# A change to a kernel

A Trainium2 kernel in raw Bass. Each change is traced through the code before it is run; then its result is given, and at the end why.

## The inputs

From the reference program:

~~~python
kernel_name = 'mk_gnn_ffn_d2_gnn_r32_ca5d2a'
~~~

The reference program's inputs, by name, type and shape:

~~~text
x: float32 [3125, 256]
src: int32 [50000]
dst: int32 [50000]
edge_weight: float32 [50000]
L0_gnn_weight: float32 [256, 256]
L0_ffn_router_w: float32 [8, 256]
L0_ffn_w1: float32 [8, 682, 256]
L0_ffn_w2: float32 [8, 256, 682]
L0_ffn_w3: float32 [8, 682, 256]
L1_gnn_W: float32 [256, 256]
L1_gnn_b: float32 [256]
L1_ffn_gamma: float32 [256]
L1_ffn_beta: float32 [256]
L1_ffn_Wr: float32 [256, 8]
L1_ffn_br: float32 [8]
L1_ffn_W1: float32 [8, 256, 512]
L1_ffn_b1: float32 [8, 512]
L1_ffn_W2: float32 [8, 512, 256]
L1_ffn_b2: float32 [8, 256]
~~~

## The kernel

This version passes the check below. Parts that the changes do not touch are left out, as marked.

~~~python
import concourse.bass as bass
from concourse import mybir
from contextlib import ExitStack
FP32 = mybir.dt.float32
FP16 = mybir.dt.float16
BF16 = mybir.dt.bfloat16
I32 = mybir.dt.int32
ALU = mybir.AluOpType
ACT = mybir.ActivationFunctionType
AX = mybir.AxisListType
P = 128
NODES, C = 3125, 256
EDGES = 50000
NT = 26
FULL = NODES // P
REST = NODES - FULL * P
ROWS = NT * P
NB = FULL + 1
EC = 392
ELAST = EDGES - (P - 1) * EC
PADKEY = NT * P
NCH = 416
RANK_AT = 6
GU = 16
HT = NCH // GU
CP = 176
SLOTS = P * NCH
# ... lines 28 to 32 left out
H0C = 6
H0R = H0 - 5 * P
H1 = 512
TT = 56
TP = 4
# ... lines 38 to 45 stand in the diff
CLAMPED = "table() limits the offsets to those of the last tile or expert before they are stored"
class Chain:
    def __init__(self, eng, sem):
        self.eng, self.sem, self.n, self.i, self.per, self.start = eng, sem, 0, None, 0, 0
    def __call__(self, ins, wait=True):
        ins.then_inc(self.sem, 1)
        self.n += 1
        if wait:
            self.sync()
    def at(self):
        if self.i is None:
            return self.n
        return self.i * self.per + (self.start + self.n)
    def sync(self, lag=0):
        self.eng.wait_ge(self.sem, self.at() - lag)
    def loop(self, count, per, body, lo=0, at_block=False):
        if lo == 0:
            body(0)
            lo = 1
        entry = self.n
        with (whole_block if at_block else plain_loop)(self.eng, lo, count) as i:
            self.n, self.i, self.per, self.start = 0, i, per, entry - lo * per
            body(i)
            assert self.n == per, (self.n, per)
            self.i, self.n = None, entry + (count - lo) * per
def after(eng, sem, value):
    if isinstance(value, int) and value <= 0:
        return
    eng.wait_ge(sem, value)
def whole_block(eng, lo, count):
    return eng.bass.Fori(lo, count, engines=bass.OrderedEngineSet([eng.engine]), head_slot={eng.engine: 0})
def turns(eng, count, body, peel=1, at_block=False):
    for i in range(peel):
        body(i)
    with (whole_block if at_block else plain_loop)(eng, peel, count) as i:
        body(i)
def plain_loop(eng, lo, count):
    return eng.Fori(lo, count)
def gnn_moe_program(nc, x_in, src, dst, edge_weight, w_gnn0, router0, w1_0, w2_0, w3_0,
                    w_gnn1, b_gnn1, gamma, beta, wr1, br1, w1_1, b1_1, w2_1, b2_1, out):
    ctx = ExitStack()
    with ctx:
        def sb(name, shape, dt=FP32):
            return ctx.enter_context(nc.sbuf_tensor(name, shape, dt))
        def sem(name):
            return ctx.enter_context(nc.semaphore(name))
# ... lines 92 to 96 left out
        xn_t = dram("xn_t", (ROWS, C))
        sorted_t = [dram("sorted0_t", (SLOTS, 3)), dram("sorted1_t", (SLOTS + NCH, 2))]
        kept_t = dram("kept_t", (P, 4 * EC))
        y_t = [dram("y0_t", (TT * P, C)), dram("y1_t", (TT * P, C))]
        tables = [support_t, u1_t, u2_t]
        X = sb("X", [P, NT * C])
        A = sb("A", [P, NT * C])
        W = sb("W", [P, 34112])
        S = sb("S", [P, 6 * C])
        iota_f = sb("iota_f", [P, P])
        ident = sb("ident", [P, P])
        below = sb("below", [P, P])
        ones = sb("ones", [P, P])
        iota_h = sb("iota_h", [P, NCH], FP16)
        pcol = sb("pcol", [P, 1])
        low_s = [sb("low0", [P, NCH]), sb("low1", [P, NCH])]
        idx_s = [sb("idx0", [P, NCH], I32), sb("idx1", [P, NCH], I32)]
        wgt_s = sb("wgt_s", [P, NCH])
        goff_sb = sb("goff_sb", [33, NCH + 2], I32)
        goff = [goff_sb[0:1, :], goff_sb[32:33, :]]
        dinv = sb("dinv", [P, NT])
        dinv2 = sb("dinv2", [P, NT])
        mv = sb("mv", [P, NT, 2])
# ... lines 120 to 127 stand in the diff
        def slots(area, at):
            return area[:, at:at + TP * C].rearrange("p (s c) -> p s c", s=TP)
        ot = slots(S, 0)
        exp_out = slots(S, 0)
        def earr(k):
            return X[:, k * EC:(k + 1) * EC]
        key_f, low_f, oth_f, wh_f, wm_f, wl_f, lane_f, chunk_f, pos_f, t1_f, t2_f = [earr(k) for k in range(11)]
        key_i, oth_i, t1_i, t2_i = [earr(k).bitcast(I32) for k in range(11, 15)]
        w_f = earr(15)
        assert 16 * EC <= NT * C
        words0 = X[:, 11 * EC:11 * EC + 3 * CP].rearrange("p (t w) -> p t w", w=3)
        back0 = X[:, 0:3 * NCH].rearrange("p (t w) -> p t w", w=3)
        behind0 = X[0:NB, 6 * EC:6 * EC + NCH]
        K0 = GU * C + 4 * P
        kept = X[:, K0:K0 + 4 * EC]
        words1 = kept[:, 0:2 * EC].rearrange("p (t w) -> p t w", w=2)
        place1 = kept[:, 2 * EC:3 * EC].bitcast(I32)
        key1 = kept[:, 3 * EC:4 * EC]
        ta1, tb1, pos1 = [S[:, k * EC:(k + 1) * EC] for k in range(3)]
        behind1 = S[0:NB, 0:NCH]
        oc = A[:, 0:SU * NCH // 2].bitcast(BF16).rearrange("p (s n) -> p s n", s=SU)
        LO = SU * NCH // 2
# ... lines 150 to 154 left out
        ZW = NCH // 4
# ... lines 156 to 164 left out
        rwT = sb("rwT", [P, 2, E8])
# ... lines 166 to 183 left out
        rows1 = wslice(GU * C)
        oh1 = wslice(4 * P)
        rows0 = X[:, 0:GU * C]
        oh0 = X[:, GU * C:GU * C + 4 * P]
        hop_rows = [r.rearrange("p (g c) -> p g c", g=GU) for r in (rows0, rows1, rows1)]
# ... lines 189 to 194 left out
        inv_tile = [S[:, INV + k * NB * TT // 2:INV + (k + 1) * NB * TT // 2].bitcast(FP16).rearrange("p (t n) -> p t n", t=NB)
                    for k in range(2)]
        xs = A[:, 0:2 * C].rearrange("p (s c) -> p s c", s=2)
# ... lines 198 to 202 left out
        yg = A[:, 0:2 * TP * C].rearrange("p (s k c) -> p s k c", s=TP, k=2)
        keptA = A[:, 3412:3412 + 4 * EC]
        words1A = keptA[:, 0:2 * EC].rearrange("p (t w) -> p t w", w=2)
        place1A = keptA[:, 2 * EC:3 * EC].bitcast(I32)
        key1A = keptA[:, 3 * EC:4 * EC]
        back1 = A[:, 5000:5000 + 2 * NCH].rearrange("p (t w) -> p t w", w=2)
# ... lines 209 to 223 left out
        gate = sb("gate", [P, 2, NT])
        gath_i = sb("gath_i", [P, 2, NT], I32)
        token_of = sb("token_of", [P, TT], I32)
        eoff = sb("eoff", [1, TT], I32)
# ... lines 228 to 231 left out
        i1 = small[:, 128:154].bitcast(I32)
        i2 = small[:, 160:186].bitcast(I32)
        est = S[0:1, 0:TT]
        ecount = S[0:1, TT:2 * TT]
        const_ready = sem("const_ready")
        dve_step = sem("dve_step")
        act_step = sem("act_step")
        pool_step = sem("pool_step")
        x_half_loaded = [sem(f"x_half{h}_loaded") for h in range(2)]
        wg0_loaded = sem("wg0_loaded")
# ... lines 242 to 248 stand in the diff
        xn_stored = [[sem(f"xn{m}_stored{h}") for h in range(2)] for m in range(2)]
        token_onehots = sem("token_onehots")
        token_mm = sem("token_mm")
        token_ready = sem("token_ready")
# ... lines 253 to 261 left out
        small_mm_out = sem("small_mm_out")
        x_reloaded = sem("x_reloaded")
        hops_added = [sem(f"hop{h}_added") for h in range(3)]
        hops_mm = [sem(f"hop{h}_mm") for h in range(3)]
# ... lines 266 to 272 stand in the diff
        sort_weighted = sem("sort_weighted")
        sort_mm = sem("sort_mm")
        sort_ready = [sem(f"sort{k}_ready") for k in range(2)]
        proj = [{n: sem(f"proj{k}_{n}") for n in ("xn", "tr", "xt", "mm", "ev")} for k in range(4)]
# ... lines 277 to 282 left out
        ffn = [{n: sem(f"ffn{m}_{n}") for n in ("tx", "fT", "h", "act", "hh", "th", "hT", "y", "ys", "bias")} for m in range(2)]
        xs_loaded = [[sem(f"xs{m}_loaded{s}") for s in range(2)] for m in range(2)]
        ys_stored = [[sem(f"ys{m}_stored{s}") for s in range(2)] for m in range(2)]
        y_gathered = [[sem(f"y{m}_gathered{s}") for s in range(TP)] for m in range(2)]
        comb_used = [sem(f"comb{m}_used") for m in range(2)]
# ... lines 288 to 290 left out
        def tile(ap3, t):
            if isinstance(t, int):
                return ap3[:, t, :]
            return ap3[:, bass.ds(t, 1), :].rearrange("p a c -> p (a c)")
        def col(ap2, t):
            return ap2[:, bass.ds(t, 1)] if not isinstance(t, int) else ap2[:, t:t + 1]
        def stores_of(h):
            return 16 * (FT + (1 if h < TR // 2 else 0))
        ON_DVE, ON_PE = (mybir.EngineType.DVE,), (mybir.EngineType.PE,)
        def in_registers(engine, row, lo, n, most):
            part = row[0:1, lo:lo + n] if isinstance(lo, int) else row[0:1, bass.ds(lo, n)]
# ... lines 302 to 307 stand in the diff
        @block.sync
        def _(sp):
            def load_x(to):
                sp.dma_start(to[:, 0:NI, :], x_in[0:NI * P, :].rearrange("(t p) c -> p t c", p=P)).then_inc(x_half_loaded[0], 16)
# ... lines 312 to 319 left out
            for k in range(2):
                w = 3 - k
                sp.dma_start(sorted_t[k][0:SLOTS, :].rearrange("(p n) w -> p (n w)", p=P).rearrange("p (n m) -> p n m", m=ZW),
                             zero.rearrange("p (a m) -> p a m", a=1).to_broadcast([P, 4 * w, ZW])
                             ).then_inc(sorted_zeroed, 16)
            def store_tiles(table, from_slots, ready, done):
                rows = table.rearrange("(t p) c -> p t c", p=P)
                def turn(i, halves=2):
                    for h in range(halves):
                        q = TP * i + 2 * h
                        sp.wait_ge(ready, q + 2)
                        sp.nop(nofuse=True)
                        sp.dma_start(rows[:, q:q + 2, :] if isinstance(q, int) else rows[:, bass.ds(q, 2), :],
                                     from_slots[:, 2 * h:2 * h + 2, :]).then_inc(done[h], 16)
# ... lines 334 to 341 stand in the diff
            load_edges(sp, place1, dst, edges_loaded[1])
            load_edges(sp, ta1.bitcast(I32), src, edges_loaded[1])
            sp.wait_ge(ranked[1], 1)
            sp.dma_start(kept_t, kept).then_inc(kept_stored, 16)
            sp.wait_ge(kept_stored, 16)
            sp.wait_ge(hops_added[0], NCH)
# ... lines 348 to 351 left out
            def mixture(m):
                yr = y_t[m].rearrange("(t p) c -> t p c", p=P)
                def store(q, s):
                    sp.wait_ge(ffn[m]["ys"], q + 1)
                    sp.nop(nofuse=True)
                    row = yr[q, :, :] if isinstance(q, int) else yr[bass.ds(q, 1), :, :].rearrange("t p c -> (t p) c")
                    sp.dma_start(row, ys[:, s, :]).then_inc(ys_stored[m][s], 16)
                with sp.Fori(0, TT // 2) as i:
                    for s in range(2):
# ... lines 361 to 368 stand in the diff
            sp.dma_start(bg, b_gnn1.rearrange("(a n) -> a n", a=1).to_broadcast([P, C])).then_inc(gnn1_loaded, 16)
            for k in range(2):
                sp.dma_start(gamT[:, k:k + 1], gamma[k * P:(k + 1) * P].rearrange("(p a) -> p a", a=1)).then_inc(gnn1_loaded, 16)
                sp.dma_start(betT[:, k:k + 1], beta[k * P:(k + 1) * P].rearrange("(p a) -> p a", a=1)).then_inc(gnn1_loaded, 16)
            sp.dma_start(wr_s, wr1.rearrange("(k p) e -> p k e", p=P)).then_inc(gnn1_loaded, 16)
            sp.dma_start(br_s, br1.rearrange("(a n) -> a n", a=1).to_broadcast([P, E8])).then_inc(gnn1_loaded, 16)
            for h in (1, 2):
                for half in range(2):
                    sp.wait_ge(hop_start[h], half + 1)
                    sp.dma_start(tables[h].rearrange("(t p) c -> p t c", p=P)[:, half * NI:(half + 1) * NI, :],
                                 a3[:, half * NI:(half + 1) * NI, :]).then_inc(hop_table[h], 16)
                if h == 1:
                    W1v = W1b.rearrange("p (e k n) -> p e k n", e=E8, k=2)
                    W2v = W2b.rearrange("p (e k n) -> p e k n", e=E8, k=4)
                    for e in range(E8):
                        sp.wait_ge(hops_mm[1], (e + 1) * (NCH // (E8 + 2)))
# ... lines 385 to 388 left out
            store_tiles(xn_t, xn[3], proj[3]["xn"], xn_stored[1])
            mixture(1)
            assert FT * TP == FULL
            for i in range(FT):
                sp.wait_ge(comb_used[1], TP * (i + 1))
                sp.dma_start(out[TP * i * P:TP * (i + 1) * P, :].rearrange("(t p) c -> p t c", p=P),
                             x3[:, TP * i:TP * (i + 1), :]).then_inc(out_done, 16)
            sp.wait_ge(comb_used[1], NT)
            sp.dma_start(out[FULL * P:NODES, :], x3[0:REST, FULL, :]).then_inc(out_done, 16)
            sp.wait_ge(out_done, 16 * (FT + 1))
            sp.wait_ge(sorted_zeroed, 32)
            for s in range(2):
                sp.wait_ge(support_out[s], stores_of(s))
                for m in range(2):
                    sp.wait_ge(ys_stored[m][s], 16 * TT // 2)
                    sp.wait_ge(xn_stored[m][s], stores_of(s))
            for h in (1, 2):
                sp.wait_ge(hop_table[h], 32)
        @block.gpsimd
        def _(pool):
# ... lines 409 to 498 stand in the diff
            pool.wait_ge(hop_table[1], 32)
            hop(1)
            pool.wait_ge(hop_table[2], 32)
            hop(2)
# ... lines 503 to 505 left out
        def _(pe):
            def project(k, rhs, n):
                sm = proj[k]
                def product(q, s):
                    pe.wait_ge(sm["xt"], q + 1)
                    after(pe, sm["ev"], q - (TP - 1))
# ... lines 512 to 515 left out
                def turn(i, tiles=TP):
                    for s in range(tiles):
                        q = TP * i + s
                        pe.wait_ge(sm["xn"], q + 1)
                        after(pe, sm["xt"], q - (TP - 1))
                        for b in range(2):
                            last = nc.tensor.transpose(ps[:, s, b * P:(b + 1) * P], xn[k][:, s, b * P:(b + 1) * P], ident[:, :])
                        last.then_inc(sm["tr"], 1)
                    if not (isinstance(i, int) and i == 0):
                        for s in range(TP):
                            product(TP * (i - 1) + s, s)
                turns(pe, FT, turn, peel=2)
                turn(FT, TR)
                for s in range(TR):
                    product(TP * FT + s, s)
# ... lines 531 to 534 left out
            def buckets_behind(k, below_t):
                pe.wait_ge(small_mm_in, k)
                nc.tensor.matmul(ps[0:33, 7, 64:64 + NCH], ones[0:NB, 0:33], below_t, start=True, stop=True).then_inc(small_mm_out, 1)
            def invert(m):
                for k in range(2):
                    pe.wait_ge(token_onehots, 2 * m + k + 1)
                    for t in range(NB):
                        last = nc.tensor.matmul(ps[:, 6, 0:TT], inv_lane[k][:, t, :], inv_tile[k][:, t, :],
                                                start=(k == 0 and t == 0), stop=(k == 1 and t == NB - 1), skip_group_check=True)
                    last.then_inc(token_mm, 1)
            def prep(e):
                for w in range(2):
                    pe.wait_ge(raw_loaded[w], e * 32 + 32)
                    for b in range(2):
                        after(pe, raw_copied, e * 12 + 2 * b + (2 if w else -6))
# ... lines 550 to 556 left out
                after(pe, raw_copied, e * 12)
# ... lines 558 to 580 left out
            def sort_columns(i):
                for s in range(SU):
# ... lines 583 to 585 left out
                    start = isinstance(i, int) and s == 0
                    for j in range(5):
                        piece = Lh[:, s, j, :] if j < 2 else Lb[:, s, j - 1, :]
                        last = nc.tensor.matmul(ps[:, j, 0:NCH], piece, oc[:, s, :],
                                                start=start, stop=not start, skip_group_check=True)
                    last.then_inc(sort_mm, 1)
            def hop(h):
                rows, oh = hop_rows[h], hop_oh[h]
                def turn(i):
                    for g in range(GU):
                        q = GU * i + g
                        pe.wait_ge(row_gathered[g], i * 16 + (16 * HT * h + 16))
                        pe.wait_ge(hops_oh[h], q + 1)
                        after(pe, hops_added[h], q - 3)
                        nc.tensor.matmul(ps[:, g % 4, 0:C], oh[:, g % 4, :], rows[:, g, :],
                                         start=True, stop=True).then_inc(hops_mm[h], 1)
                if h == 0:
                    turns(pe, RANK_AT, turn)
# ... lines 604 to 606 left out
                    with pe.Fori(RANK_AT + 1, HT) as i:
                        turn(i)
                else:
                    turns(pe, HT, turn)
            def mixture(m):
                sm = ffn[m]
# ... lines 613 to 615 left out
                def turn_x(q, s, i):
                    pe.wait_ge(xs_loaded[m][s], i * 16 + 16)
                    for b in range(2):
                        last = nc.tensor.transpose(ps[:, 6, b * P:(b + 1) * P], xs[:, s, b * P:(b + 1) * P], ident[:, :])
                    last.then_inc(sm["tx"], 1)
# ... lines 621 to 626 left out
                def up(q, e):
                    pe.wait_ge(sm["fT"], q + 1)
                    if m == 0:
                        for part in range(4):
                            for b in range(2):
                                at = b * 2 * H0 + part * HALF
                                last = nc.tensor.matmul(ps[:, part, 0:HALF], fT[:, b * P:(b + 1) * P],
                                                        W13[:, bass.ds(e * W13N + at, HALF)], start=(b == 0), stop=(b == 1))
# ... lines 635 to 640 left out
                def down(q, e, count=None):
# ... lines 642 to 644 left out
                    if count is not None:
                        pe.wait_ge(counted_onehot, count + 1)
# ... lines 647 to 656 left out
                def turn(i, last=False):
                    for s in range(2):
                        q = 2 * i + s
                        first = isinstance(i, int) and i == 0 and s == 0
                        if not first:
                            turn_h(q - 1)
                        up(q, expert(q))
                        if not (last and s == 1):
                            turn_x(q + 1, 1 - s, i + s)
                        if not first:
                            down(q - 1, expert(q - 1), i if m == 0 and s == 1 else None)
                turn_x(0, 0, 0)
                turns(pe, TT // 2 - 1, turn)
                turn(TT // 2 - 1, last=True)
                turn_h(TT - 1)
                down(TT - 1, expert(TT - 1))
            pe.wait_ge(raw_copied, 12 * E8)
            turns(pe, (EC - CP) // SU, sort_columns)
            hop(0)
# ... lines 676 to 686 left out
            hop(1)
            hop(2)
# ... lines 689 to 697 left out
        def _(act):
            AF = nc.scalar.activation
            def evacuation(q, s, n):
                act.wait_ge(proj[0]["mm"], q + 1)
                after(act, support_out[s // 2], n * 16)
                AF(ot[:, s, :], ps[:, TP + s, 0:C], ACT.Copy).then_inc(proj[0]["ev"], 1)
            def exps(q, s, n):
                act.wait_ge(proj[2]["ev"], q + 1)
                after(act, act_step, q - (TP - 2))
                AF(exp_out[:, s, :], tile(a3, q), ACT.Exp, bias=col(rstd, q), accum_out=col(dinv2, q)).then_inc(act_step, 1)
            def project(k, evacuate=None):
                late = 2 if k == 2 else 1
                sm = proj[k]
                def turn(i, tiles=TP):
                    for s in range(tiles):
                        q = TP * i + s
                        act.wait_ge(sm["tr"], q + 1)
                        after(act, sm["mm"], q - (TP - 1))
                        if k == 3:
                            scale_shift(xT[k][:, s, :], ps[:, s, 0:C]).then_inc(sm["xt"], 1)
                        else:
                            AF(xT[k][:, s, :], ps[:, s, 0:C], ACT.Copy).then_inc(sm["xt"], 1)
                    if evacuate and not (isinstance(i, int) and i < late):
                        for s in range(TP):
                            evacuate(TP * (i - late) + s, s, i - late)
                turns(act, FT, turn, peel=3)
                turn(FT, TR)
                if evacuate:
                    for i in range(FT + 1 - late, FT + 1):
                        for s in range(TP if i < FT else TR):
# ... lines 728 to 736 left out
            def load_raw(part, e):
                if part < 2:
                    t = (w1_0, w3_0)[part]
                    tv = t[e, :, :] if isinstance(e, int) else t[bass.ds(e, 1), :, :].rearrange("a h c -> (a h) c")
                    act.dma_start(raw13[:, part, 0:5, :], tv[0:5 * P, :].rearrange("(j p) c -> p j c", p=P)).then_inc(raw_loaded[part], 16)
                    act.dma_start(raw13[0:H0R, part, 5, :], tv[5 * P:H0, :]).then_inc(raw_loaded[part], 16)
                else:
                    tv = w2_0[e, :, :] if isinstance(e, int) else w2_0[bass.ds(e, 1), :, :].rearrange("a c h -> (a c) h")
                    act.dma_start(raw2, tv.rearrange("(m p) h -> p m h", p=P)).then_inc(raw_loaded[2], 16)
            def prep(e, last=False):
                def next_raw(part):
                    if not last:
                        act.nop(nofuse=True)
                        load_raw(part, e + 1)
                n = 0
                for w in range(2):
                    for b in range(2):
                        for half in range(2):
                            n += 1
                            width = 512 if half == 0 else H0 - 512
                            at = b * 2 * H0 + w * H0 + half * 512
# ... lines 758 to 760 left out
                            AF(W13[:, bass.ds(e * W13N + at, width)] if not isinstance(e, int) else W13[:, e * W13N + at:e * W13N + at + width],
                               ps[:, 2 * b + half, 0:width], ACT.Copy).then_inc(raw_copied, 1)
                for j0, j1, r, bank, at in ((0, 2, P, 4, 0), (2, 4, P, 5, 0), (4, 5, P, 6, 0), (5, 6, H0R, 6, C)):
                    n += at == 0
# ... lines 765 to 768 left out
                    AF(W2[0:r, bass.ds(e * W2N + j0 * C, width)] if not isinstance(e, int) else W2[0:r, e * W2N + j0 * C:e * W2N + j0 * C + width],
                       ps[0:r, bank, at:at + width], ACT.Copy).then_inc(raw_copied, 1)
# ... lines 771 to 779 left out
            AF(rwT[:, :, :].rearrange("p k e -> p (k e)"), ps[:, 4, 0:2 * E8], ACT.Copy).then_inc(act_step, 1)
# ... lines 781 to 783 left out
            def weigh(i):
                for s in range(SU):
                    q = SU * i + s
                    act.wait_ge(sort_onehot_plain, q + 1)
                    after(act, sort_mm, q - SU + 1)
                    for j, part in enumerate((wh_f, wm_f, wl_f)):
# ... lines 790 to 805 stand in the diff
                    act.wait_ge(sm["tx"], q + 1)
                    if m == 1:
                        scale_shift(fT, ps[:, 6, 0:C]).then_inc(sm["fT"], 1)
                    else:
                        AF(fT, ps[:, 6, 0:C], ACT.Copy).then_inc(sm["fT"], 1)
                def transposed_h(q):
                    act.wait_ge(sm["th"], q + 1)
                    if m == 0:
                        AF(hT[:, 0:512], ps[:, 4, :], ACT.Copy)
                        AF(hT[:, 512:640], ps[:, 5, 0:P], ACT.Copy)
                        AF(hT[0:H0R, 640:768], ps[0:H0R, 5, P:2 * P], ACT.Copy).then_inc(sm["hT"], 1)
                    else:
                        AF(hT[:, 0:512], ps[:, 4, :], ACT.Copy).then_inc(sm["hT"], 1)
# ... lines 819 to 826 left out
                def turn(i, last=False):
                    for s in range(2):
                        q = 2 * i + s
                        if not (isinstance(i, int) and i == 0 and s == 0):
                            transposed_h(q - 1)
                        if m == 0:
                            nonlinear(q)
                        if not (last and s == 1):
                            transposed_x(q + 1)
                        if m == 1:
                            nonlinear(q)
                transposed_x(0)
# ... lines 839 to 845 stand in the diff
            AF(ta, tb, ACT.Exp).then_inc(act_to_dve, 1)
            mixture(0)
            act.wait_ge(small_mm_out, 7)
            AF(wgT[:, 0, :], ps[:, 0, 0:C], ACT.Copy)
            AF(wgT[:, 1, :], ps[:, 1, 0:C], ACT.Copy).then_inc(wgT_ready, 1)
# ... lines 851 to 860 stand in the diff
            root(5)
            project(3)
            act.wait_ge(dve_to_act, 6)
            AF(v3, v3, ACT.Exp).then_inc(act_to_dve, 1)
            mixture(1)
        @block.vector
        def _(dve):
            V = nc.vector
            ch = Chain(dve, dve_step)
            loop = ch.loop
            MID_TURN = -(-NI // TP)
            def tile_stats(lo, hi, xv=x3):
                for t in range(lo, hi):
                    ch(V.bn_stats(stats[:, t - lo, :], xv[:, t, :]), wait=False)
                ch.sync()
                for t in range(lo, hi):
                    ch(V.bn_aggr(mv[:, t, :], stats[:, t - lo, :]), wait=False)
                ch.sync()
            def half_stats(half, xv=x3):
                tile_stats(NI * half, NI * (half + 1), xv)
# ... lines 881 to 886 left out
            def mv_mean(t):
                return mv[:, bass.ds(t, 1), 0:1].rearrange("p a b -> p (a b)") if not isinstance(t, int) else mv[:, t, 0:1]
# ... lines 889 to 891 left out
            ch(V.memset(small[:, :], 0.0), wait=False)
# ... lines 893 to 895 left out
            dve.wait_ge(pool_step, 3)
# ... lines 897 to 905 left out
            def running_pair(b):
                pair = [(n, t) for n, t in ((b, (t1_f, t2_f)), (b + 1, (earr(13), earr(14)))) if n < NB]
                lag = len(pair) - 1
                for n, (t, _) in pair:
                    ch(V.tensor_scalar(t, key_f, float(n), None, ALU.is_equal), wait=False)
                for n, (t, u) in pair:
                    ch.sync(lag)
                    ch(V.tensor_tensor_scan(u, t, t, init[:, n:n + 1], ALU.add, ALU.max), wait=False)
                for n, (t, u) in pair:
                    ch.sync(lag)
                    ch(V.tensor_tensor(u, t, u, ALU.mult), wait=False)
                for n, (t, u) in pair:
                    ch.sync(lag if n == b else 0)
                    ch(V.tensor_tensor(pos_f, pos_f, u, ALU.add), wait=False)
                ch.sync()
            def offsets_begin(below_t):
                ch(V.tensor_tensor(padn[0:NB, 0:NB], incl[0:NB, 0:NB], ident[0:NB, 0:NB], ALU.mult))
                ch(V.tensor_reduce(small[0:NB, 188:189], padn[0:NB, 0:NB], AX.X, ALU.add))
                V.tensor_scalar(below_t, iota_h[0:NB, 0:NCH], float(P), small[0:NB, 188:189], ALU.mult, ALU.is_ge).then_inc(small_mm_in, 1)
            def table(starts, count, n, width, ends):
                ch(V.memset(count, 0.0))
                for b in range(n):
                    ch(V.scalar_tensor_tensor(count, starts, incl[0:1, b:b + 1], count, ALU.is_ge, ALU.add))
                ch(V.tensor_scalar(count, count, float(ends), float(width), ALU.min, ALU.mult))
            def split_key(key, low_out, tile_out, low_i, tile_i):
                ch(V.tensor_scalar(tile_i, key, 7, None, ALU.arith_shift_right), wait=False)
                ch(V.tensor_scalar(low_i, key, P - 1, None, ALU.bitwise_and))
                ch(V.tensor_copy(tile_out, tile_i), wait=False)
# ... lines 934 to 939 left out
            def offsets(k, row):
                ch(V.memset(goff[k][:, 0:2], 0), wait=False)
                ch(V.tensor_scalar(goff[k][:, 2:NCH + 2], ps[row:row + 1, 7, 64:64 + NCH], float(NB - 1), float(C), ALU.min, ALU.mult))
            dve.wait_ge(edges_loaded[0], 96)
            split_key(key_i, low_f, key_f, t2_i, t1_i)
            ch(V.tensor_scalar(oth_f, oth_i, -float(MID), None, ALU.add), wait=False)
            for b in range(NB):
                ch(V.tensor_scalar((t1_f, t2_f, pos_f, lane_f)[b % 4], key_f, float(b), None, ALU.is_equal, ALU.add,
                                   accum_out=cnt[:, b:b + 1]), wait=(b % 4 == 3))
            ch.sync()
            V.memset(pos_f, 0.0).then_inc(small_mm_in, 1)
            bf = t1_i.bitcast(BF16)[:, 0:EC]
# ... lines 952 to 956 left out
            for n, part in enumerate((low_f, oth_f, w_f)):
                ch(V.tensor_copy(words0[:, :, n], part[:, 0:CP]), wait=False)
# ... lines 959 to 963 left out
            for half in range(2):
                dve.wait_ge(x_half_loaded[half], 16 + 16 * half)
                half_stats(half, x0)
            inverse_root(1)
            def give(i, tiles=TP):
                for s in range(tiles):
                    q = TP * i + s
                    after(dve, proj[0]["tr"], q - (TP - 1))
                    normalise(q, xn[0][:, s, :], rstd, x0).then_inc(proj[0]["xn"], 1)
            for n in range(NB // 2 + 1):
                if n <= FT:
                    give(n, TP if n < FT else TR)
                running_pair(2 * n)
            ch(V.tensor_scalar(t1_i, pos_f, -1.0, None, ALU.add))
            ch(V.tensor_scalar(t2_i, t1_i, P - 1, None, ALU.bitwise_and), wait=False)
            ch(V.tensor_scalar(t1_i, t1_i, 7, None, ALU.arith_shift_right))
            ch(V.tensor_copy(lane_f, t2_i), wait=False)
            ch(V.tensor_copy(chunk_f, t1_i))
            V.scalar_tensor_tensor(t2_i, lane_f, float(NCH), chunk_f, ALU.mult, ALU.add).then_inc(ranked[0], 1)
            dve.wait_ge(raw_transposed, 11 * E8)
            def sort_columns(i):
                for s in range(SU):
                    q = SU * i + s
                    c = q + CP
                    after(dve, sort_mm, q - SU + 1)
# ... lines 989 to 992 left out
            turns(dve, (EC - CP) // SU, sort_columns)
            dve.wait_ge(sort_mm, EC - CP)
            dve.wait_ge(placed_back[0], 16)
            ch(V.scalar_tensor_tensor(low_s[0][:, :], back0[:, :, 0], -1.0, ps[:, 0, 0:NCH], ALU.add, ALU.add), wait=False)
            ch(V.scalar_tensor_tensor(idx_s[0][:, :], back0[:, :, 1], float(MID), ps[:, 1, 0:NCH], ALU.add, ALU.add), wait=False)
            ch(V.tensor_tensor(wgt_s[:, :], back0[:, :, 2], ps[:, 4, 0:NCH], ALU.add))
            ch(V.tensor_tensor(wgt_s[:, :], wgt_s[:, :], ps[:, 3, 0:NCH], ALU.add))
            V.tensor_tensor(wgt_s[:, :], wgt_s[:, :], ps[:, 2, 0:NCH], ALU.add).then_inc(sort_ready[0], 1)
            dve.wait_ge(sort_ready[0], 1)
# ... lines 1002 to 1004 left out
            def hop(h):
# ... lines 1006 to 1014 left out
                def add(q, g, at):
                    dve.wait_ge(hops_mm[h], q + 1)
# ... lines 1017 to 1021 left out
                def turn(i, beside=()):
                    for g in range(GU):
                        q = GU * i + g
                        if g % 8 == 0:
                            offs = offsets_of(q)
                        onehot(q, g)
                        if not (isinstance(i, int) and i == 0 and g < 2):
                            add(q - 2, (g - 2) % GU, offs[g % 8])
                        if g in beside:
                            beside[g](i)
# ... lines 1032 to 1045 left out
                dve.wait_ge(hops_added[h], NCH)
# ... lines 1047 to 1049 left out
            def second_words(i):
                dve.wait_ge(edges_loaded[1], 64)
                ch(V.tensor_copy(words1[:, :, 1], ta1.bitcast(I32)), wait=False)
                split_key(place1, words1[:, :, 0], key1, tb1.bitcast(I32), pos1.bitcast(I32))
            def second_count(n):
                def count(i):
# ... lines 1056 to 1085 left out
            for half in range(2):
                dve.wait_ge(x_half_loaded[half], 2 * (16 + 16 * half))
                part = slice(half * NI * C, (half + 1) * NI * C)
                V.scalar_tensor_tensor(X[:, part], A[:, part], 0.0, X[:, part], ALU.max, ALU.add).then_inc(relu_added, 1)
                dve.wait_ge(relu_added, half + 1)
# ... lines 1091 to 1093 left out
                def turn(i, tiles=TP):
                    for s in range(tiles):
                        q = TP * i + s
                        after(dve, proj[k]["tr"], q - (TP - 1))
                        if s % 2 == 0:
                            after(dve, xn_stored[m][s // 2], i * 16)
                        normalise(q, xn[k][:, s, :], rstd).then_inc(proj[k]["xn"], 1)
                    if not (isinstance(i, int) and i < 2):
                        take(TP * (i - 2), TP)
# ... lines 1103 to 1137 left out
            def places(m):
# ... lines 1139 to 1148 left out
                ch(V.tensor_scalar(gath_i[:, :, :].rearrange("p k t -> p (k t)"), fpos, -1.0, 0.0, ALU.add, ALU.max), wait=False)
# ... lines 1150 to 1158 left out
                for k in range(2):
# ... lines 1160 to 1162 left out
                    ch(V.tensor_tensor(inv_tile[k], iota_h[:, 0:TT].rearrange("p (a n) -> p a n", a=1).to_broadcast([P, NB, TT]),
                                       spread(tiles, TT), ALU.is_equal), wait=False)
                    ch(V.tensor_tensor(inv_lane[k], iota_h[:, 0:P].rearrange("p (a n) -> p a n", a=1).to_broadcast([P, NB, P]),
                                       spread(lanes, P), ALU.is_equal))
                    V.tensor_tensor(inv_tile[k], inv_tile[k], spread(token[:, 0:NB], TT), ALU.mult).then_inc(token_onehots, 1)
# ... lines 1168 to 1172 left out
                V.tensor_scalar(token_of[:, :], ps[:, 6, 0:TT], float(MID), None, ALU.add).then_inc(token_ready, 1)
            def combine(m):
                def turn(i, tiles=TP):
                    for s in range(tiles):
                        t = TP * i + s
                        dve.wait_ge(y_gathered[m][s], i * 32 + 32)
                        ch(V.scalar_tensor_tensor(tile(x3, t), yg[:, s, 0, :], col(gate[:, 0, :], t), tile(x3, t), ALU.mult, ALU.add))
                        V.scalar_tensor_tensor(tile(x3, t), yg[:, s, 1, :], col(gate[:, 1, :], t), tile(x3, t), ALU.mult, ALU.add).then_inc(comb_used[m], 1)
                if m == 0:
                    loop(MID_TURN, TP, turn)
                    dve.wait_ge(comb_used[m], MID_TURN * TP)
                    half_stats(0)
                    loop(FT, TP, turn, lo=MID_TURN)
                    dve.wait_ge(comb_used[m], FT * TP)
# ... lines 1187 to 1190 left out
                dve.wait_ge(comb_used[m], NT)
# ... lines 1192 to 1206 left out
            def mixture(m):
# ... lines 1208 to 1211 left out
                def hidden(q):
# ... lines 1213 to 1218 left out
                    else:
                        e = in_registers(ON_DVE, eoff, q, 1, E8 - 1)[0]
                        dve.wait_ge(sm["h"], q + 1)
                        V.tensor_tensor(sil[:, 0:H1], ps[:, 0, :], b1b[:, bass.ds(e * H1, H1)], ALU.add).then_inc(sm["bias"], 1)
                def result(q, s, i):
# ... lines 1224 to 1231 left out
                    else:
                        V.tensor_tensor(ys[:, s, :], ps[:, 7, 0:C], b2b[:, bass.ds(e * C, C)], ALU.add).then_inc(sm["ys"], 1)
                def turn(i):
                    if m == 0:
                        after(dve, sm["y"], 2 * i - 1)
                        V.tensor_tensor(low_oh, iota_h[:, 1:P + 1].rearrange("p (a n) -> p a n", a=1).to_broadcast([P, DU, P]),
                                        some(words1A[:, :, 0], i * DU, P), ALU.is_equal)
                        V.tensor_tensor(tile_oh, iota_h[:, 0:NT].rearrange("p (a n) -> p a n", a=1).to_broadcast([P, DU, NT]),
                                        some(key1A, i * DU, NT), ALU.is_equal).then_inc(counted_onehot, 1)
                    for s in range(2):
                        q = 2 * i + s
                        hidden(q)
                        if s == 1:
                            result(q - 1, 0, i)
                        elif not (isinstance(i, int) and i == 0):
                            result(q - 1, 1, i - 1)
# ... lines 1248 to 1253 left out
            ch(V.tensor_scalar(low_s[1][:, :], back1[:, :, 0], -1.0, None, ALU.add), wait=False)
            V.tensor_copy(idx_s[1][:, :], back1[:, :, 1]).then_inc(sort_ready[1], 1)
# ... lines 1256 to 1295 left out
            for half in range(2):
                for t in range(half * NI, (half + 1) * NI):
                    ch(V.scalar_tensor_tensor(tile(x3, t), tile(a3, t), col(rstd, t), tile(x3, t), ALU.add, ALU.add), wait=False)
# ... lines 1299 to 1334 left out
~~~

## The check

Each version is built for the chip and then run in the instruction-level simulator with its race detector on. The run must end, and the outputs must be finite and agree with the reference within bounds. A version can fail by a data race, a semaphore race, a deadlock, NaN or inf, wrong values, a read of memory that it has not written, or a refusal by the build. The simulator fills memory that was never written with NaN and refuses most reads of bytes that still belong to an earlier tile.

## Change 1, to the kernel above

~~~diff
--- before.py
+++ after.py
@@ -38,8 +38,8 @@
 FT = NT // TP
 TR = NT - FT * TP
 FIRST = 3
-PRE = 4
-GP = (EC // (TT // 2) - 2) // 2
+PRE = 112
+GP = (EC - PRE) // TT
 EPS = 1e-5
 BIG = 3.0e38
 HALF = H0 // 2
@@ -120,8 +120,6 @@
         rstd = sb("rstd", [P, NT])
         stats = S[:, 0:NT // 2 * 6].rearrange("p (t n) -> p t n", n=6)
         small = sb("small", [P, 192])
-        istage = sb("istage", [P, 32], I32)
-        pstage = sb("pstage", [P, 2, 14])
         x3 = X[:, :].rearrange("p (t c) -> p t c", c=C)
         a3 = A[:, :].rearrange("p (t c) -> p t c", c=C)
         ps = ctx.enter_context(nc.psum_tensor("ps", [P, 8, 512], FP32))
@@ -242,7 +240,7 @@
         edges_loaded = [sem("edges0_loaded"), sem("edges1_loaded")]
         sorted_zeroed = sem("sorted_zeroed")
         ranked = [sem("ranked0"), sem("ranked1")]
-        placed = [[sem(f"placed{k}_{h}") for h in range(2)] for k in range(2)]
+        placed = [[sem(f"placed{k}_{g}") for g in range(4)] for k in range(2)]
         placed_back = [sem("placed0_back"), sem("placed1_back")]
         kept_stored = sem("kept_stored")
         relu_added = sem("relu_added")
@@ -266,7 +264,6 @@
         hops_oh = [sem(f"hop{h}_onehot") for h in range(3)]
         row_gathered = [sem(f"row_gathered{g}") for g in range(GU)]
         hop_table = [sem(f"hop{h}_table") for h in range(3)]
-        hop_staged = [sem(f"hop{h}_staged") for h in range(3)]
         hop_start = [sem(f"hop{h}_start") for h in range(3)]
         sort_onehot = sem("sort_onehot")
         sort_onehot_plain = sem("sort_onehot_plain")
@@ -302,6 +299,8 @@
             _, regs = nc.values_load_multi_w_load_instructions(part, engines=engine, min_val=0, max_val=most,
                                                               skip_runtime_bounds_check_because=CLAMPED)
             return regs
+        def placed_in(columns, g):
+            return sum(16 for c in range(columns) if c // 4 % 4 == g)
         def load_edges(eng, arr, vec, done):
             eng.dma_start(arr[0:P - 1, :], vec[0:(P - 1) * EC].rearrange("(p t) -> p t", t=EC)).then_inc(done, 16)
             eng.dma_start(arr[P - 1:P, 0:ELAST], vec[(P - 1) * EC:EDGES].rearrange("(p t) -> p t", p=1)).then_inc(done, 16)
@@ -334,8 +333,8 @@
                 turns(sp, FT, turn)
                 turn(FT, TR // 2)
             store_tiles(support_t, ot, proj[0]["ev"], support_out)
-            for h in range(2):
-                sp.wait_ge(placed[0][h], 64 * (CP // 8))
+            for g in range(4):
+                sp.wait_ge(placed[0][g], placed_in(CP, g))
             sp.wait_ge(sort_mm, EC - CP)
             sp.dma_start(back0, sorted_t[0].rearrange("(p n) w -> p n w", p=P)).then_inc(placed_back[0], 16)
             sp.wait_ge(edges_cleared, 2)
@@ -361,8 +360,8 @@
                         store(2 * i + s, s)
             store_tiles(xn_t, xn[1], proj[1]["xn"], xn_stored[0])
             mixture(0)
-            for h in range(2):
-                sp.wait_ge(placed[1][h], 64 * (EC // 8))
+            for g in range(4):
+                sp.wait_ge(placed[1][g], placed_in(EC, g))
             sp.dma_start(back1, sorted_t[1][0:SLOTS, :].rearrange("(p n) w -> p n w", p=P)).then_inc(placed_back[1], 16)
             sp.wait_ge(ffn[0]["y"], TT)
             sp.dma_start(wgn, w_gnn1.rearrange("(m p) c -> p m c", p=P)).then_inc(gnn1_loaded, 16)
@@ -409,90 +408,53 @@
             pool.iota(iota_f[:, :], [[1, P]], base=0, channel_multiplier=0, allow_small_or_imprecise_dtypes=True).then_inc(pool_step, 1)
             pool.iota(iota_h[:, :], [[1, NCH]], base=0, channel_multiplier=0, allow_small_or_imprecise_dtypes=True).then_inc(pool_step, 1)
             pool.iota(pcol[:, :], [[0, 1]], base=0, channel_multiplier=1, allow_small_or_imprecise_dtypes=True).then_inc(pool_step, 1)
-            pch = Chain(pool, pool_step)
-            pch.n = 3
-            def stage(*pairs):
-                for dst_ap, src_ap in pairs:
-                    pch(pool.tensor_copy(dst_ap, src_ap), wait=False)
-                pch.sync()
-                pool.nop(nofuse=True)
-            def at(ap, lo, n):
-                return ap[:, lo:lo + n] if isinstance(lo, int) else ap[:, bass.ds(lo, n)]
             def hop(h):
-                rows = hop_rows[h]
-                def turn(i):
-                    for half in range(2):
-                        pool.wait_ge(hop_staged[h], 2 * i + (half + 1))
-                        pool.nop(nofuse=True)
-                        st = istage[:, 8 * half:8 * half + 8]
-                        for g in range(8):
-                            pool.indirect_dma_start(rows[:, 8 * half + g, :], None, tables[h],
-                                                    bass.IndirectOffsetOnAxis(ap=st[:, g:g + 1], axis=0)
-                                                    ).then_inc(row_gathered[8 * half + g], 16)
-                turns(pool, HT, turn)
-            def place(k, places, words, count, n):
-                def turn(i):
-                    for half in range(2):
-                        place_group(k, places, words, i * 2 * n + n * half, half, n, i * (16 * n))
-                pch.loop(count, 4, turn)
-            def place_group(k, places, words, c0, half, n, done_before):
-                w = 3 - k
-                after(pool, placed[k][half], done_before)
-                st = istage[:, 8 * half:8 * half + n]
-                pst = pstage[:, half, 0:n * w].rearrange("p (t w) -> p t w", w=w)
-                stage((st, at(places, c0, n)), (pst, words[:, c0:c0 + n, :] if isinstance(c0, int) else words[:, bass.ds(c0, n), :]))
-                for g in range(n):
-                    pool.indirect_dma_start(sorted_t[k], bass.IndirectOffsetOnAxis(ap=st[:, g:g + 1], axis=0),
-                                            pst[:, g, :], None).then_inc(placed[k][half], 16)
+                rows, edges = hop_rows[h], idx_s[0 if h == 0 else 1]
+                for q in range(NCH):
+                    if q % 4 == 0:
+                        after(pool, hops_mm[h], q + 4 - GU)
+                    pool.indirect_dma_start(rows[:, q % GU, :], None, tables[h],
+                                            bass.IndirectOffsetOnAxis(ap=edges[:, q:q + 1], axis=0)
+                                            ).then_inc(row_gathered[q % GU], 16)
+            def place(k, places, words, lo, hi):
+                for c in range(lo, hi):
+                    if c % 4 == 0:
+                        after(pool, placed[k][c // 4 % 4], 64 * (c // 16))
+                    pool.indirect_dma_start(sorted_t[k], bass.IndirectOffsetOnAxis(ap=places[:, c:c + 1], axis=0),
+                                            words[:, c, :], None).then_inc(placed[k][c // 4 % 4], 16)
             def mixture_rows(m):
                 pool.wait_ge(token_ready, m + 1)
                 for h in range(2):
                     pool.wait_ge(xn_stored[m][h], stores_of(h))
-                def turn(i):
-                    st = istage[:, 16:18]
-                    for s in range(2):
-                        after(pool, xs_loaded[m][s], i * 16)
-                    stage((st, at(token_of, 2 * i, 2)))
-                    for s in range(2):
-                        if not (isinstance(i, int) and i == 0):
-                            pool.wait_ge(ffn[m]["tx"], 2 * i + (s - 1))
-                            pool.nop(nofuse=True)
-                        pool.indirect_dma_start(xs[:, s, :], None, xn_t,
-                                                bass.IndirectOffsetOnAxis(ap=st[:, s:s + 1], axis=0)
-                                                ).then_inc(xs_loaded[m][s], 16)
-                        if m == 0:
-                            place_group(1, place1A, words1A, i * 2 * GP + (PRE * 2 * (GP + 1) + GP * s), s, GP,
-                                        i * (16 * GP) + 16 * PRE * (GP + 1))
-                pch.loop(TT // 2, 5 if m == 0 else 1, turn)
+                for q in range(TT):
+                    after(pool, ffn[m]["tx"], q - 1)
+                    pool.indirect_dma_start(xs[:, q % 2, :], None, xn_t,
+                                            bass.IndirectOffsetOnAxis(ap=token_of[:, q:q + 1], axis=0)
+                                            ).then_inc(xs_loaded[m][q % 2], 16)
+                    if m == 0:
+                        place(1, place1A, words1A, PRE + GP * q, PRE + GP * (q + 1))
             def mixture_gather(m):
                 for s in range(2):
                     pool.wait_ge(ys_stored[m][s], 16 * TT // 2)
-                def turn(i, halves=2):
-                    for h in range(halves):
-                        t = TP * i + 2 * h
-                        after(pool, comb_used[m], t - 2)
-                        st = istage[:, 20 + 4 * h:24 + 4 * h].rearrange("p (k s) -> p k s", k=2)
-                        stage((st, gath_i[:, :, t:t + 2] if isinstance(t, int) else gath_i[:, :, bass.ds(t, 2)]))
-                        for s in range(2):
-                            for k in range(2):
-                                pool.indirect_dma_start(yg[:, 2 * h + s, k, :], None, y_t[m],
-                                                        bass.IndirectOffsetOnAxis(ap=st[:, k, s:s + 1], axis=0)
-                                                        ).then_inc(y_gathered[m][2 * h + s], 16)
-                pch.loop(FT, 2, turn)
-                turn(FT, TR // 2)
+                for t in range(NT):
+                    after(pool, comb_used[m], t + 1 - TP)
+                    for k in range(2):
+                        pool.indirect_dma_start(yg[:, t % TP, k, :], None, y_t[m],
+                                                bass.IndirectOffsetOnAxis(ap=gath_i[:, k, t:t + 1], axis=0)
+                                                ).then_inc(y_gathered[m][t % TP], 16)
             pool.wait_ge(edges_cleared, 1)
             load_edges(pool, key_i, src, edges_loaded[0])
             load_edges(pool, oth_i, dst, edges_loaded[0])
             load_edges(pool, w_f, edge_weight, edges_loaded[0])
             pool.wait_ge(sorted_zeroed, 32)
             pool.wait_ge(ranked[0], 1)
-            place(0, t2_i, words0, CP // 8, 4)
+            place(0, t2_i, words0, 0, CP)
             for s in range(2):
                 pool.wait_ge(support_out[s], stores_of(s))
             pool.wait_ge(sort_ready[0], 1)
             hop(0)
             pool.wait_ge(kept_loaded, 16)
-            place(1, place1A, words1A, PRE, GP + 1)
+            place(1, place1A, words1A, 0, PRE)
             mixture_rows(0)
             mixture_gather(0)
             pool.wait_ge(sort_ready[1], 1)
@@ -790,16 +752,6 @@
                         last = AF(Lb[:, s, 1 + j, :], Lb[:, s, 0, :], ACT.Copy, scale=col(part, q + CP))
                     last.then_inc(sort_weighted, 1)
             turns(act, (EC - CP) // SU, weigh)
-            def stage_indices(h):
-                edges = idx_s[0 if h == 0 else 1]
-                act.wait_ge(sort_ready[0 if h == 0 else 1], 1)
-                def turn(i):
-                    for half in range(2):
-                        g0 = i * GU + 8 * half
-                        after(act, hops_mm[h], g0 - 8)
-                        AF(istage[:, 8 * half:8 * half + 8], edges[:, g0:g0 + 8] if isinstance(g0, int) else edges[:, bass.ds(g0, 8)],
-                           ACT.Copy).then_inc(hop_staged[h], 1)
-                turns(act, HT, turn)
             def mixture(m):
                 sm = ffn[m]
                 def transposed_x(q):
@@ -839,7 +791,6 @@
                 turns(act, TT // 2 - 1, turn)
                 turn(TT // 2 - 1, last=True)
                 transposed_h(TT - 1)
-            stage_indices(0)
             root(2)
             project(1)
             act.wait_ge(dve_to_act, 3)
@@ -851,10 +802,6 @@
             act.wait_ge(dve_to_act, 4)
             AF(dinv[:, :], dinv2[:, :], ACT.Sqrt)
             root(4)
-            for h in (1, 2):
-                if h == 2:
-                    act.wait_ge(hops_mm[1], NCH)
-                stage_indices(h)
             project(2, exps)
             act.wait_ge(act_step, 1 + NT)
             AF(dinv2[:, :], dinv2[:, :], ACT.Ln).then_inc(log_sum_ready, 1)
~~~

### Trace

1. Hunks in order.
 - PRE becomes 112; GP becomes (392-112)//56 = 5.
 - `istage` and `pstage` (SBUF) are removed.
 - `placed[k]` grows from 2 to 4 semaphores.
 - `hop_staged` (3 semaphores) is removed.
 - `placed_in` is new.
 - sp's waits before `back0` and `back1` use four semaphores.
 - The Pool functions `hop`, `place`, `mixture_rows` and `mixture_gather` are unrolled, with offsets and words read straight from `idx_s`, `t2_i`, `place1A`, `words0`, `words1A`, `token_of` and `gath_i`.
 - ACT loses `stage_indices`, its calls, and `act.wait_ge(hops_mm[1], NCH)`.

2. Do the columns cover 0..391 once? `place(1, ..., 0, PRE)` covers 0..111. For q = 0 the mixture places 112..116; for q = 27, 247..251; for q = 55, 387..391. 112 + 56·5 = 392 = EC. For k = 0 the range is 0..175 = CP. Nothing is missed or repeated.

3. Can the `placed` waits pass early? Column c uses semaphore c//4%4 and, at c%4 == 0, waits for 64·(c//16).
 - c = 0, 4, 8, 12: value 0, no wait. c = 16: semaphore 0 at 64, exactly columns 0..3. c = 112: semaphore 0 at 448 = 7 groups of 4.
 - c = 388: 388//4 = 97, semaphore 1, 64·24 = 1536, which is columns up to 375 in that residue.
 - Each value is the total of all increments issued so far on that semaphore. The Trainium skill's DMA page warns that DMAs sharing a semaphore fill each other's counts; here no later group is issued until the full total is in, so only full completion meets the wait.
 - A five-column batch may split a group (112..116 begins the group 116..119), but the wait sits before the group's first column. The counts hold across the split.

4. Do sp's totals match? `placed_in(176, g)` is 11 groups·64 = 704 for each g. `placed_in(392, g)`: 24 full rounds give 1536, and columns 384..391 add 64 to g = 0 and g = 1, so 1600, 1600, 1536, 1536; the sum is 6272 = 392·16. Every wait is reached and means all landed.

5. Staging let the source be overwritten early; is a source now changed under a DMA?
 - k = 0: `t2_i` is X[5488:5880] and `words0` is X[4312:4840]. `oh0` (X[4096:4608]) and `kept` (X[4608:6176]) overlap them. The `kept` loads on sp come after its four `placed[0]` waits. DVE's hop one-hots come after `dve.wait_ge(placed_back[0], 16)`, a load that sp issues after the same waits. The exact place of the second `edges_cleared` increment is left out.
 - Before ranking, `running_pair` uses earr(14) as scratch, but `t2_i` is rewritten last with `.then_inc(ranked[0], 1)`, which Pool waits for.
 - k = 1: `keptA` is A[3412:4980]; `xs` is A[0:512], `yg` A[0:2048], `back1` A[5000:5832]. None overlaps. The later overwriting of A sits behind DVE's use of `back1`, loaded after all four `placed[1]` waits; DVE's own wait for it is in a left-out line.

6. `hop`, slot reuse. At q%4 == 0 the wait is `hops_mm[h]` ≥ q-12.
 - q = 0..12: no wait, 16 slots filled. q = 16: ≥ 4, so matmuls 0..3 are done, the former readers of slots 0..3. q = 208: ≥ 196, matmuls 192..195. q = 412: ≥ 400, matmuls 396..399.
 - PE at q needs `row_gathered[q % 16]` at 16·(q//16)+16 plus 416 per hop; HT = 26 gathers per semaphore per hop give 416. The next gather on a semaphore follows the matmul that consumed the previous one. PE waits only for a gather whose gate is at least 12 matmuls behind. No cycle and no mixed counts.

7. Between hops: `hop(2)` writes `rows1`, as `hop(1)` did, with no `hops_mm[2]` gate for its first 16. Does the removed ACT wait matter? Pool first takes `hop_table[2]` ≥ 32, whose stores follow `hop_start[2]`; DVE has `dve.wait_ge(hops_added[h], NCH)` and each added column follows its matmul. The `hop_start` increments are left out, but table u2 is the result of hop 1. The removed wait guarded `istage`, which is gone.

8. First readers of the offsets. `idx_s[0]` is written before the `sort_ready[0]` instruction, with chain syncs between; Pool waits for `sort_ready[0]`. `idx_s[1]` carries `.then_inc(sort_ready[1], 1)`, and Pool waits for it before hop 1. `rows0` (X[0:4096]) overwrites the sort inputs and `back0`; all of DVE's reads precede `sort_ready[0]`, and ACT's scaled pieces were consumed by `sort_mm` = EC-CP. Closed without `hop_staged`.

9. `mixture_rows`: `tx` ≥ q-1 before gather q into slot q%2. q = 2 needs 1 (row 0 transposed), q = 55 needs 54 (row 53). The previous `xs_loaded` increment was consumed by PE's transpose, so dropping the explicit `xs_loaded` wait loses only the `istage` guard. Interleaved places wait only for earlier places, so PE cannot be starved in a cycle.

10. `mixture_gather`: slot t%4, `comb_used` ≥ t-3. t = 4 needs 1, t = 25 needs 22 (t = 21 combined). Each semaphore gets 32 per turn, which matches `i * 32 + 32`; t = 24 and 25 serve the two-tile tail. `gath_i` is rewritten for m = 1 only after combine(0) took all gathers; `token_of` only after every `xs` load was consumed.

11. Removed ACT blocks: is `project(2)` now early? Its first PSUM read waits for `sm["tr"]`. The former ACT order served both hops before `project(2)`, so PE's `project(2)` must follow its `hop(2)`, and transposes complete after those matmuls. The same holds for `project(1)` after `hop(0)`. ACT idles at these waits.

12. Build legality. Offsets are [P, 1] I32 columns and words are contiguous [P, 2] or [P, 3] rows, all in SBUF; no Pool operand is in PSUM. Waits are now constants placed directly before DMAs, a form such as `pool.wait_ge(edges_cleared, 1)` followed by `load_edges` also takes. Pool holds about 2,030 indirect DMAs. `pool_step` still reaches 3 for `dve.wait_ge(pool_step, 3)`. Semaphores rise by 8-4-3 = 1; SBUF shrinks.
 - Descriptor space: at most about 16 places plus 2 row gathers in flight, against 16 in a hop. The Trainium skill gives a 16 KiB per partition carveout; at about 9 descriptors per engine per side for 128 rows, this is modest.

13. Weighing: no fault found. The riskiest new access is the direct DMA read of `words0` and `t2_i` in X, reused by hop 0 and `kept`; it is closed by `sp.wait_ge(placed[0][g], placed_in(CP, g))` ahead of both. Remaining doubt lies in left-out lines such as the `hop_start` and `edges_cleared` increments. The forecast is a pass.

Verdict before the run: it passes the check (chance of passing: 85 in 100).

### Result

The version passed the check. It also gave the right result on a Trainium2 chip.

## Why change 1 passed

A near version failed with a semaphore race:

~~~text
SemaphoreRace: Pool (I-380) waits for semaphore $112 placed0_0 >= 64, which can be met by Pool (I-333) (incremented it to 16), Pool (I-339) (incremented it to 32), Pool (I-345) (incremented it to 48), Pool (I-351) (incremented it to 64) and also by Pool (I-357) (incremented it to 80), Pool (I-363) (incremented it to 96), Pool (I-369) (incremented it to 112), Pool (I-375) (incremented it to 128): on hardware the wait may pass after either.
~~~

From that version to this one:

~~~diff
--- before.py
+++ after.py
@@ -241,5 +241,5 @@
         sorted_zeroed = sem("sorted_zeroed")
         ranked = [sem("ranked0"), sem("ranked1")]
-        placed = [[sem(f"placed{k}_{h}") for h in range(2)] for k in range(2)]
+        placed = [[sem(f"placed{k}_{g}") for g in range(4)] for k in range(2)]
         placed_back = [sem("placed0_back"), sem("placed1_back")]
         kept_stored = sem("kept_stored")
@@ -300,4 +300,6 @@
                                                               skip_runtime_bounds_check_because=CLAMPED)
             return regs
+        def placed_in(columns, g):
+            return sum(16 for c in range(columns) if c // 4 % 4 == g)
         def load_edges(eng, arr, vec, done):
             eng.dma_start(arr[0:P - 1, :], vec[0:(P - 1) * EC].rearrange("(p t) -> p t", t=EC)).then_inc(done, 16)
@@ -332,6 +334,6 @@
                 turn(FT, TR // 2)
             store_tiles(support_t, ot, proj[0]["ev"], support_out)
-            for h in range(2):
-                sp.wait_ge(placed[0][h], 16 * (CP // 2))
+            for g in range(4):
+                sp.wait_ge(placed[0][g], placed_in(CP, g))
             sp.wait_ge(sort_mm, EC - CP)
             sp.dma_start(back0, sorted_t[0].rearrange("(p n) w -> p n w", p=P)).then_inc(placed_back[0], 16)
@@ -359,6 +361,6 @@
             store_tiles(xn_t, xn[1], proj[1]["xn"], xn_stored[0])
             mixture(0)
-            for h in range(2):
-                sp.wait_ge(placed[1][h], 16 * (EC // 2))
+            for g in range(4):
+                sp.wait_ge(placed[1][g], placed_in(EC, g))
             sp.dma_start(back1, sorted_t[1][0:SLOTS, :].rearrange("(p n) w -> p n w", p=P)).then_inc(placed_back[1], 16)
             sp.wait_ge(ffn[0]["y"], TT)
@@ -417,9 +419,8 @@
             def place(k, places, words, lo, hi):
                 for c in range(lo, hi):
-                    if c % 8 == 0:
-                        for h in range(2):
-                            after(pool, placed[k][h], 16 * (c // 2 - 4))
+                    if c % 4 == 0:
+                        after(pool, placed[k][c // 4 % 4], 64 * (c // 16))
                     pool.indirect_dma_start(sorted_t[k], bass.IndirectOffsetOnAxis(ap=places[:, c:c + 1], axis=0),
-                                            words[:, c, :], None).then_inc(placed[k][c % 2], 16)
+                                            words[:, c, :], None).then_inc(placed[k][c // 4 % 4], 16)
             def mixture_rows(m):
                 pool.wait_ge(token_ready, m + 1)
~~~

The place most likely to break was the throttle in `place`, which limits the scatters in flight. In the near version column c counted on `placed[k][c % 2]`, and at `c % 8 == 0` Pool waited for `16 * (c // 2 - 4)`. At c = 16 that is 64, while columns 0, 2, ..., 14 had already put eight DMAs, 128 in all, on `placed0_0`. The message lists those eight, I-333 to I-375, and says that I-380 can be met by the first four or by the later ones.

The passing version counts four consecutive columns on `placed[k][c // 4 % 4]` and waits for `64 * (c // 16)`. At c = 16 semaphore 0 has had only columns 0..3, so 64 is everything issued on it. At c = 388 semaphore 1 has had 24 groups, 1536, which is again the wait. sp's `placed_in` totals are complete too: 704 each for CP; 1600, 1600, 1536, 1536 for EC.

The deciding rule comes from the message, and the Trainium skill's DMA page supports it: DMAs in flight on one semaphore can fill each other's counts. In the unrolled `place` nothing is staged, so the near wait seems only to limit what is in flight. Whether its race would harm a chip was not run.

The trace in hindsight. Step 3 decided it: it tested whether the `placed` waits can pass early and found each equal to all increments issued so far. Step 4 confirmed the final totals. Steps 5 and 7 lean on `edges_cleared` and `hop_start` increments that are left out. Step 10 takes the order of `places(1)` and `combine(0)`, and step 11 that of PE's projections and hops, without seeing the calls. Step 12 carries the nine descriptors of a plain 1 MiB transfer over to indirect scatters, which is a guess. The pass settles the ordering doubts for the checker, and the build's acceptance. The chip run gave the right result, without proving every ordering there.

To carry over. When a change throttles unrolled DMAs on a few shared semaphores, compare each wait with every increment already issued on that semaphore at that point; the wait names definite DMAs when it equals that full total, or when each increment beyond its count is ordered after the increments that it counts.
